# A change to a kernel

A Trainium2 kernel in raw Bass. Each change is traced through the code before it is run; then its result is given, and at the end why.

## The inputs

From the reference program:

~~~python
kernel_name = 'mk_prb_d1_jaxref_r4_b4ee80'
~~~

The reference program's inputs, by name, type and shape:

~~~text
L0_attn_x: float32 [2, 2048, 256]
L0_attn_Wq: float32 [256, 256]
L0_attn_Wk: float32 [256, 256]
L0_attn_Wv: float32 [256, 256]
L0_attn_Wo: float32 [256, 256]
L0_attn_bo: float32 [256]
L0_ffn_router_w: float32 [8, 256]
L0_ffn_expert_w1: float32 [8, 1024, 256]
L0_ffn_expert_w2: float32 [8, 256, 1024]
~~~

## The kernel

This version passes the check below. Parts that the changes do not touch are left out, as marked.

~~~python
from contextlib import ExitStack
import concourse.bass as bass
from concourse import mybir
ALU = mybir.AluOpType
ACT = mybir.ActivationFunctionType
F32 = mybir.dt.float32
F16 = mybir.dt.float16
I32 = mybir.dt.int32
AX = mybir.AxisListType.X
P = 128
B, SEQ, D = 2, 2048, 256
TOK = B * SEQ
NT = TOK // P
NW = SEQ // P
HEADS, LH, DH = 16, 4, 16
GD = (HEADS - LH) * DH
LD = LH * DH
KC = D // P
E, F, TOPK = 8, 1024, 2
FC = F // P
G = 2 * P
NG = (TOK * TOPK + E * (G - 1)) // G
NB = G // P * NG
PAD = P
BIG = 3.0e38
XS, WS, HS, AS = 256.0, 64.0, 16.0, 64.0
QS = 16.0
UN_XW, UN_AW, UN_HW = 1 / (XS * WS), 1 / (AS * WS), 1 / (HS * WS)
CQ, CK, CR, CV = 0, GD, 2 * GD, 2 * GD + E
NTOKC = CV + D
GA, GB = 128, 64
CTX = GA + 1 + GB + 1
VC = LD + CTX
DS = bass.ds
def block_kernel(nc, x, wq, wk, wv, wo, bo, rwt, w1c, w2c, out):
    with ExitStack() as ctx:
        def sb(name, shape, dt=F32):
            return ctx.enter_context(nc.sbuf_tensor(name, shape, dt))
        def sem(name):
            return ctx.enter_context(nc.semaphore(name))
        def pair(name, shape, dt=F32):
            return [sb(f"{name}{b}", shape, dt) for b in range(2)]
        xn_rows = nc.dram_tensor("xn_rows", (TOK + PAD, D), F32).ap()
        w1h, w1l = sb("w1h", [P, E * KC * F], F16), sb("w1l", [P, E * KC * F], F16)
        w2h, w2l = sb("w2h", [P, E * FC * D], F16), sb("w2l", [P, E * FC * D], F16)
        stage = pair("stage", [P, F])
        wtok = [sb(f"wtok{n}", [P, KC, NTOKC], F16) for n in "hl"]
        wqk = [sb(f"wqk{n}", [P, KC, 2, LH, 2, DH], F16) for n in "hl"]
        wout = [sb(f"wout{n}", [P, KC, D], F16) for n in "hl"]
        ident = sb("ident", [P, P])
# ... lines 51 to 55 left out
        xin, xn, xb = pair("xin", [P, D]), pair("xn", [P, D]), pair("xb", [P, D])
# ... lines 57 to 64 left out
        ss, pt = sb("ss", [P, LH, 2 * P]), sb("pt", [P, LH, 2, P])
        spare = pair("spare", [P, LH, 2 * P])
# ... lines 67 to 71 left out
        attn, res = pair("attn", [P, D]), pair("res", [P, D])
        rows_from, rows_to = pair("rows_from", [P, 2], I32), pair("rows_to", [P, 2], I32)
        ath, atl = pair("ath", [P, D], F16), pair("atl", [P, D], F16)
        bank = [ctx.enter_context(nc.psum_tensor(f"bank{n}", [P, 512], F32)) for n in range(8)]
        def view(t, off, *shape, dt=F32):
            n = 1
            for m in shape:
                n *= m
            flat = t[:].rearrange("p a b -> p (a b)") if len(t.shape) == 3 else (
                t[:].rearrange("p a b c -> p (a b c)") if len(t.shape) == 4 else t[:])
            if dt is F16:
                ap = flat[:, off:off + n // 2].bitcast(F16)
            else:
                ap = flat[:, off:off + n]
                if dt is not F32:
                    ap = ap.bitcast(dt)
            names = "abcd"[:len(shape)]
            if len(shape) == 1:
                return ap
            return ap.rearrange(f"p ({' '.join(names)}) -> p {' '.join(names)}",
                                **{c: m for c, m in zip(names[:-1], shape[:-1])})
        small = spare[1]
        c0 = 0
# ... lines 95 to 133 left out
        with nc.Block() as block:
            @block.sync
            def _(sp):
                for b in range(2):
                    sp.dma_start(xin[b][:], x[b * SEQ:b * SEQ + P, :]).then_inc(x_loaded[b], 16)
                for name, w in (("q", wq), ("k", wk), ("v", wv), ("o", wo)):
                    sp.dma_start(wsrc[name], w.rearrange("(k p) n -> p k n", p=P)).then_inc(got_w, 16)
                sp.dma_start(rsrc, rwt.rearrange("(k p) n -> p k n", p=P)).then_inc(got_w, 16)
                sp.dma_start(bias[:], bo.partition_broadcast(P)).then_inc(got_c, 16)
                for m, w in enumerate((w1c, w2c)):
                    sp.dma_start(stage[m][:], w[0:P, :]).then_inc(w_loaded[m], 16)
                sp.wait_ge(zeroed, 1)
                sp.dma_start(xn_rows[TOK:TOK + PAD, :], zero_rows).then_inc(padded, 16)
                sp.dma_start(out[TOK:TOK + PAD, :], zero_rows).then_inc(padded, 16)
                sp.wait_ge(got_c, 16)
                sp.wait_ge(padded, 32)
            @block.gpsimd
            def _(pool):
                pool.memset(ident[:], 0.0).then_inc(pool_const, 1)
                pool.memset(causal[:, 0:2 * P], 0.0).then_inc(pool_const, 1)
                pool.memset(causal[:, 2 * P:3 * P], BIG).then_inc(pool_const, 1)
                pool.memset(ctx_mask[:], 1.0).then_inc(pool_const, 1)
                pool.memset(minus_half[:], -0.5).then_inc(pool_const, 1)
                pool.memset(low_row[:], -QS * UN_XW).then_inc(pool_const, 1)
                pool.wait_ge(pool_const, 6)
                pool.affine_select(out=ident[:], in_=ident[:], compare_op=ALU.not_equal, fill=1.0, base=0,
                                   pattern=[[-1, P]], channel_multiplier=1).then_inc(pool_const, 1)
                pool.affine_select(out=causal[:, P:2 * P], in_=causal[:, P:2 * P], compare_op=ALU.is_ge,
                                   fill=BIG, base=0, pattern=[[-1, P]], channel_multiplier=1).then_inc(pool_const, 1)
                step = 8
                for c0, width in ((0, GA), (GA + 1, GB)):
                    v = ctx_mask[:, c0:c0 + width].rearrange("p (h e) -> p h e", e=DH)
                    for base, mult, sign in ((0, 1, -DH), (DH - 1, -1, DH)):
                        pool.wait_ge(pool_const, step)
                        pool.affine_select(out=v, in_=v, compare_op=ALU.is_ge, fill=0.0, base=base,
                                           pattern=[[sign, width // DH], [0, DH]],
                                           channel_multiplier=mult).then_inc(pool_const, 1)
                        step += 1
                for base, mult, sign in ((-DH, 1, -32), (31, -1, 32)):
                    pool.wait_ge(pool_const, step)
                    pool.affine_select(out=low_row[:, 0:LH], in_=low_row[:, 0:LH], compare_op=ALU.is_ge, fill=0.0,
                                       base=base, pattern=[[sign, LH]], channel_multiplier=mult).then_inc(pool_const, 1)
                    step += 1
                pool.memset(sm["one"], 1.0)
                for name, pattern, base, mult in (("order", [-1, E], E, 0), ("jiota", [1, NG], 0, 0),
                                                  ("pcol", [0, 1], 0, 1), ("tok", [P, NT], -TOK, 1)):
                    ins = pool.iota(sm[name], pattern=[pattern], base=base, channel_multiplier=mult,
                                    allow_small_or_imprecise_dtypes=True)
                ins.then_inc(pool_const, 1)
                pool.wait_ge(s["veps_in"], 1)
                pool.tensor_tensor(rstd[0][:], veps[0][:], minus_half[:], ALU.pow).then_inc(s["rstd_in"], 1)
            @block.scalar
            def _(act):
                act.wait_ge(got_w, 80)
                for dst, src in jobs:
                    act.activation(dst(0), src, ACT.Copy, scale=WS).then_inc(w_hi, 1)
            @block.vector
            def _(dve):
                for b in range(2):
                    dve.memset(kt[b][:], 0.0).then_inc(zeroed, 1)
                    dve.memset(val[b][1][:, 0:LD], 0.0)
                    dve.memset(cum[b][:], 0.0)
                    dve.memset(ke[b][:, GD:D], 0.0)
                    for odd in range(2):
                        dve.memset(val[b][odd][:, LD + GA:LD + GA + 1], 1.0)
                        dve.memset(val[b][odd][:, VC - 1:VC], 1.0)
                dve.wait_ge(x_loaded[0], 16)
                dve.bn_stats(stats[0][:], xin[0][:]).then_inc(s["stats_in"], 1)
                dve.wait_ge(s["stats_in"], 1)
                dve.bn_aggr(mv[0][:], stats[0][:]).then_inc(s["aggregated"], 1)
                dve.wait_ge(s["aggregated"], 1)
                dve.tensor_scalar(veps[0][:], mv[0][:, 1:2], 1e-5, None, ALU.add).then_inc(s["veps_in"], 1)
                dve.wait_ge(s["rstd_in"], 1)
                dve.tensor_scalar(xn[0][:], xin[0][:], mv[0][:, 0:1], rstd[0][:], ALU.subtract,
                                  ALU.mult).then_inc(s["xn_in"], 1)
                for c, (dst, src) in enumerate(jobs):
                    dve.wait_ge(w_hi, c + 1)
                    dve.scalar_tensor_tensor(out=dst(1), in0=src, scalar=WS, in1=dst(0),
                                             op0=ALU.mult, op1=ALU.subtract).then_inc(w_lo, 1)
                dve.wait_ge(pool_const, 14)
                dve.tensor_reduce(low_row[:, LH:LH + 1], low_row[:, 0:LH], AX, ALU.add)
                dve.wait_ge(w_lo, len(jobs))
                for b in range(2):
                    dve.memset(qs[b][:, GD:D], 0.0)
        def stepper(eng, name, first):
            value = eng.alloc_register(name)
            eng.reg_mov(value, first)
            def wait(semaphore, written_out=None):
                if written_out is not None:
                    eng.wait_ge(semaphore, written_out)
                else:
                    eng.wait_ge(semaphore, value)
                    eng.reg_add(value, value, 1)
            return wait
        class Step:
            def __init__(self, eng, i, b, u=None):
                self.eng, self.i, self.b, self.u = eng, i, b, i % 2 if u is None else u
            def has(self, off):
                return not isinstance(self.i, int) or 0 <= 2 * self.i + self.b + off < NT
            def last(self, n):
                return isinstance(self.i, int) and 2 * self.i + self.b == NT + n
            def row(self, off):
                return (self.b + off) % 2
# ... lines 237 to 244 left out
            def wait(self, semaphore, off):
                c = self.b + off + 1
                if isinstance(self.i, int):
                    if 2 * self.i + c > 0:
                        self.eng.wait_ge(semaphore, 2 * self.i + c)
                else:
                    self.eng.wait_ge(semaphore, 2 * self.i + c)
            def wait_dma(self, semaphores, off):
                k = self.window(off) + 1
                if not isinstance(k, int) or k > 0:
                    self.eng.wait_ge(semaphores[self.row(off)], 16 * k)
        HEAD = 4
        def tile_stepper(eng, name, off):
            wait = stepper(eng, name, HEAD + off + 1)
            return lambda semaphore, t: wait(semaphore, 2 * t.i + t.b + off + 1 if isinstance(t.i, int) else None)
        def steps(eng, emit):
            for t in range(HEAD):
                emit(Step(eng, t // 2, t % 2))
            with eng.Fori(HEAD // 4, (NT - 4) // 4) as n:
                for t in range(4):
                    emit(Step(eng, 2 * n + t // 2, t % 2, t // 2))
            for t in range(NT - 4, NT + 3):
                emit(Step(eng, t // 2, t % 2))
        def three(pe, dst, lhs, rhs, chunks):
            terms = [(k, a, c) for k in chunks for a, c in ((0, 0), (0, 1), (1, 0))]
            for n, (k, a, c) in enumerate(terms):
                ins = pe.matmul(dst, lhs(a, k), rhs(c, k), start=(n == 0), stop=(n == len(terms) - 1))
            return ins
        b_xnt, b_tok0, b_tok1, b_s, b_ctx, b_att, b_out = bank[0], bank[1], bank[2], bank[3:5], bank[5], bank[6], bank[7]
        TE = NT * E
# ... lines 275 to 277 left out
        both = view(spare[0], TE, NT, E, dt=F16)
# ... lines 279 to 281 left out
        nbk, nbi, incb, offb = view(xb[0], 0, E), view(xb[0], E, E, dt=I32), view(xb[0], 2 * E, E), view(xb[0], 3 * E, E)
        cmp = view(ss, 0, NG, E)
        CH, MB = 2, 4
# ... lines 285 to 287 left out
        slot_row = view(xn[0], 0, NB, dt=I32)
        slot_gate = view(xn[0], NB, NB)
        expert_of = view(xn[1], 0, NG, dt=I32)
# ... lines 291 to 309 left out
        def route_values(pool):
            val = sm["val"].rearrange("p t c v -> p (t c) v")
            pool.wait_ge(val_in, 1)
            with pool.Fori(0, NT * TOPK // CH // MB) as i:
                for m in range(MB):
# ... lines 315 to 317 left out
                    pool.tensor_tensor(blk_vals[m][:, 0, :, :], onehot_blk[m][:, 0:1, :].to_broadcast([P, 2, NB]),
                                       val[:, col, :].rearrange("p c v -> p (c v)").unsqueeze(2)
                                       .to_broadcast([P, 2, NB]), ALU.mult).then_inc(vals_in, 1)
        def route_act(act):
            act.wait_ge(gate_exp, 1)
# ... lines 323 to 334 left out
        def route_counts(pe):
# ... lines 336 to 339 left out
            pe.matmul(bank[0][:, 0:TE], tri, flat, start=True, stop=True)
            pe.matmul(bank[1][:, 0:TE], ones16, flat, start=True, stop=True).then_inc(counted, 1)
        def route_tables(pe):
            pe.wait_ge(zeros_in, 1)
# ... lines 344 to 355 left out
        done = [0]
        def then(dve, ins):
            done[0] += 1
            ins.then_inc(routed, 1)
            dve.wait_ge(routed, done[0])
        def per_token(ap):
            return ap.unsqueeze(2).to_broadcast([P, NT, E])
        def per_expert(ap):
            return ap.unsqueeze(1).to_broadcast([P, NT, E])
        def route_top2(dve):
# ... lines 366 to 375 left out
            pick(rest, sm["m2"], oh2)
            dve.tensor_tensor(both, oh1, oh2, ALU.add).then_inc(both_in, 1)
            dve.tensor_tensor(sm["dn"], sm["m2"], sm["m1"], ALU.subtract).then_inc(gate_exp, 1)
        def route_slots(dve):
# ... lines 380 to 393 left out
            then(dve, dve.tensor_tensor(rank, bank[0][:, 0:TE].rearrange("p (t e) -> p t e", e=E),
                                   excl.rearrange("p e t -> p t e"), ALU.add))
            then(dve, dve.tensor_scalar(nbi, incl[:, :, NT - 1], float(G - 1), None, ALU.add))
            then(dve, dve.tensor_scalar(nbi, nbi, 8, None, ALU.arith_shift_right))
            then(dve, dve.tensor_copy(nbk, nbi))
            then(dve, dve.tensor_tensor_scan(incb, sm["one"][:, 0:E], nbk, 0.0, ALU.mult, ALU.add))
            then(dve, dve.tensor_tensor(offb, incb, nbk, ALU.subtract))
# ... lines 401 to 434 left out
        with nc.Block() as block:
            @block.sync
            def _(sp):
                def load_x(t, off):
                    sp.dma_start(xin[t.row(off)][:], x[DS(t.first_row(off), P), :]).then_inc(x_loaded[t.row(off)], 16)
                def load_weights(t, off):
                    m, w = t.row(off), (w1c, w2c)[t.row(off)]
                    sp.dma_start(stage[m][:], w[DS(t.window(off) * P, P), :]).then_inc(w_loaded[m], 16)
                def store_xn(t, off):
                    b = t.row(off)
                    t.wait(s["xn_in"], off)
                    sp.dma_start(xn_rows[DS(t.first_row(off), P), :], xn[b][:]).then_inc(xn_stored[b], 16)
                def step(t):
                    if t.has(-3):
                        b = t.row(-3)
                        t.wait(s["res_in"], -3)
                        sp.dma_start(out[DS(t.first_row(-3), P), :], res[b][:]).then_inc(res_stored[b], 16)
                    if t.has(-2):
                        b = t.row(-2)
                        t.wait(s["res_in"], -4)
                        sp.dma_start(xb[b][:], x[DS(t.first_row(-2), P), :]).then_inc(xb_loaded[b], 16)
                    if t.has(1):
                        store_xn(t, 1)
                    if t.has(3):
                        load_x(t, 3)
                    if t.has(2):
                        t.wait(s["stage_lo"], 0)
                        load_weights(t, 2)
                first = Step(sp, 0, 0)
                store_xn(first, 0)
                load_x(first, 2)
                steps(sp, step)
                for b in range(2):
                    sp.wait_ge(xn_stored[b], 16 * NW)
                    sp.wait_ge(res_stored[b], 16 * NW)
            @block.gpsimd
            def _(pool):
                wait_hi = tile_stepper(pool, "hi_value", 0)
                def step(t):
                    if t.has(-1):
                        b = t.row(-1)
                        t.wait(s["kexp_in"], -1)
                        pool.tensor_tensor(ke[b][:, 0:GD], ke[b][:, 0:GD], krelu[b][:], ALU.add).then_inc(s["ke_in"], 1)
                    if t.has(1):
                        rstd_of(t, 1)
                    if t.has(-2):
                        b = t.row(-2)
                        t.wait(s["new_in"], -2)
                        t.wait(s["att_ps"], -2)
                        pool.tensor_tensor(cum[b][:], cum0[b][:], new1[b][:], ALU.add).then_inc(s["cum_in"], 1)
                        if t.last(1):
                            route_constants(pool)
                        t.wait_dma(xb_loaded, -2)
                        pool.tensor_tensor(xb[b][:], xb[b][:], bias[:], ALU.add).then_inc(s["xb_in"], 1)
                    if t.has(0):
                        m = t.row(0)
                        hi, lo = ((w1h, w1l), (w2h, w2l))[m]
                        wait_hi(s["stage_hi"], t)
                        pool.tensor_scalar(stage[m][:], stage[m][:], WS, 1.0, ALU.mult, ALU.mult).then_inc(s["stage_up"], 1)
                        t.wait(s["stage_up"], 0)
                        pool.tensor_tensor(lo[:, DS(t.window(0) * F, F)], stage[m][:], hi[:, DS(t.window(0) * F, F)],
                                           ALU.subtract).then_inc(s["stage_lo"], 1)
                def rstd_of(t, off):
                    b = t.row(off)
                    t.wait(s["veps_in"], off)
                    pool.tensor_tensor(rstd[b][:], veps[b][:], minus_half[:], ALU.pow).then_inc(s["rstd_in"], 1)
                steps(pool, step)
                route_values(pool)
# ... lines 503 to 669 left out
            def _(dve):
# ... lines 671 to 702 left out
                def step(t):
                    if t.has(-3):
# ... lines 705 to 708 left out
                        dve.scalar_tensor_tensor(out=res[b][:], in0=b_out[:, D:2 * D], scalar=UN_AW, in1=xb[b][:],
                                                 op0=ALU.mult, op1=ALU.add).then_inc(s["res_in"], 1)
                    if t.has(0):
                        b = t.row(0)
# ... lines 713 to 732 left out
                    if t.has(-1):
# ... lines 734 to 740 left out
                        t.wait(s["new0_in"], -1)
                        dve.tensor_tensor(cum0[b][:], cum[b][:], new0[b][:], ALU.add).then_inc(s["cum0_in"], 1)
                    if t.has(-2):
                        b = t.row(-2)
# ... lines 745 to 747 left out
                    if t.has(-1):
                        b = t.row(-1)
                        t.wait(s["cum0_in"], -1)
                        dve.tensor_scalar(den[b][:, :, 1], cum0[b][:, GA:CTX:GB + 1], 1e-6, None,
                                          ALU.add).then_inc(s["den_in"], 1)
                    if t.has(1):
                        normed(t, 1)
# ... lines 755 to 792 left out
                    if t.has(0):
                        b = t.row(0)
                        t.wait(s["qexp_in"], 0)
                        dve.tensor_reduce(qsum[b][:], heads(qs[b][:, 0:GD]), AX, ALU.add).then_inc(s["qsum_in"], 1)
                        t.wait(s["qsum_in"], 0)
                        dve.reciprocal(qrec[b][:], qsum[b][:]).then_inc(s["qrec_in"], 1)
# ... lines 799 to 806 left out
                        route_slots(dve)
                steps(dve, step_or_route)
                route_onehots(dve)
        H = G // P
        FQ = FC // 4
        bX, bH, bY = bank[0], bank[1:5], bank[5:7]
        xg = [[xin[0], xin[1]], [xb[0], xb[1]]]
        yg = [[res[0], res[1]], [attn[0], attn[1]]]
        xh = [view(stage[0], m * D, KC, G, dt=F16) for m in range(2)]
        xl = [view(stage[0], (2 + m) * D, KC, G, dt=F16) for m in range(2)]
        hid = [view(buf, q * FQ * G, FQ * G) for buf in (ss, small) for q in range(2)]
        hh, hl = view(pt, 0, FC, G, dt=F16), view(spare[0], 0, FC, G, dt=F16)
        names = ("xgt xgh_in xgl_in h0 h1 h2 h3 hid0 hid1 hid2 hid3 hh0 hh1 hh2 hh3 hl0 hl1 hl2 hl3 "
                 "y_ps0 y_ps1 y_in0 y_in1 from_in to_in").split()
        e = {n: sem("e_" + n) for n in names}
        gathered = [sem(f"gathered{m}") for m in range(2)]
        scattered = [sem(f"scattered{m}") for m in range(2)]
        def groups(run, emit, first=0):
            for j in range(first):
                emit(j // 2, j % 2)
            with run.Fori(first // 2, (NG - 3) // 2) as i:
                for m in range(2):
                    emit(i, m)
            for j in range(NG - 3, NG):
                emit(j // 2, j % 2)
        def upto(i, m, ahead=0):
            return 2 * i + (m + ahead + 3)
        def slot(i, m, ahead):
            return (m + ahead) % 2, i + (m + ahead) // 2
        def beyond(i, m, ahead):
            return isinstance(i, int) and 2 * i + m + ahead >= NG
        def quarter(ap, q):
            return ap[:, q * FQ:(q + 1) * FQ, :].rearrange("p f n -> p (f n)")
        with nc.Block() as block:
            @block.gpsimd
            def _(pool):
                wait_rows = stepper(pool, "rows_value", 1)
                wait_y = [stepper(pool, f"y{h}_value", 3) for h in range(H)]
                def gather(i, m, ahead):
                    if beyond(i, m, ahead):
                        return
                    n, _k = slot(i, m, ahead)
                    pool.wait_ge(e["from_in"], upto(i, m, ahead))
                    wait_rows(e["xgt"])
                    for h in range(H):
                        pool.indirect_dma_start(out=xg[n][h][:], out_offset=None, in_=xn_rows,
                                                in_offset=bass.IndirectOffsetOnAxis(ap=rows_from[n][:, h:h + 1], axis=0))\
                            .then_inc(gathered[n], 16)
                def step(i, m):
                    gather(i, m, 3)
                    n, k = slot(i, m, -1)
                    pool.wait_ge(e["to_in"], upto(i, m))
                    for h in range(H):
                        if h:
                            pool.wait_ge(scattered[m], 16 * (H * i + h))
                        elif not (isinstance(k, int) and k < 0):
                            pool.wait_ge(scattered[n], 16 * (H * k + H))
                        wait_y[h](e[f"y_in{h}"])
                        pool.indirect_dma_start(out=out, in_=yg[m][h][:], in_offset=None, compute_op=ALU.add,
                                                out_offset=bass.IndirectOffsetOnAxis(ap=rows_to[m][:, h:h + 1], axis=0))\
                            .then_inc(scattered[m], 16)
                for n in range(3):
                    gather(0, n, 0)
                groups(pool, step, first=2)
                for m in range(2):
                    pool.wait_ge(scattered[m], 16 * H * ((NG + 1 - m) // 2))
            @block.tensor
            def _(pe):
                for n in ("xgt", "h0", "h1", "h2", "h3", "y_ps0", "y_ps1"):
                    pe.sem_inc(e[n], 2)
                def turn_rows(i, m, ahead):
                    if beyond(i, m, ahead):
                        return
                    n, k = slot(i, m, ahead)
                    pe.wait_ge(gathered[n], 16 * (H * k + H))
                    pe.wait_ge(e["xgl_in"], upto(i, m, ahead - 1))
                    for h in range(H):
                        for c in range(KC):
                            c0 = c * G + h * P
                            ins = pe.transpose(bX[:, c0:c0 + P], xg[n][h][:, c * P:(c + 1) * P], ident[:])
                    ins.then_inc(e["xgt"], 1)
                def first(i, m, ahead, between=lambda: None):
                    if beyond(i, m, ahead):
                        return
                    n, k = slot(i, m, ahead)
                    which = pe.value_load(expert_of[0:1, DS(2 * i + m + ahead, 1)], min_val=0, max_val=E - 1)
                    pe.wait_ge(e["xgl_in"], upto(i, m, ahead))
                    xt = (xh[n], xl[n])
                    for f in range(FC):
                        if f == FC // 2:
                            between()
                        if f % FQ == 0:
                            pe.wait_ge(e[f"hid{f // FQ}"], upto(i, m, ahead - 1))
                        ins = three(pe, bH[f // FQ][:, f % FQ * G:(f % FQ + 1) * G],
                                    lambda a, c: (w1h, w1l)[a][:, DS(which * (KC * F) + (c * F + f * P), P)],
                                    lambda a, c: xt[a][:, c, :], range(KC))
                        if f % FQ == FQ - 1:
                            ins.then_inc(e[f"h{f // FQ}"], 1)
                def step(i, m):
                    first(i, m, 1)
                    turn_rows(i, m, 2)
                    which = pe.value_load(expert_of[0:1, DS(2 * i + m, 1)], min_val=0, max_val=E - 1)
                    for h in range(H):
                        pe.wait_ge(e[f"y_in{h}"], upto(i, m, -1))
                        for f in range(FC):
                            if h == 0 and f % FQ == 0:
                                pe.wait_ge(e[f"hl{f // FQ}"], upto(i, m))
                            for a, c in ((0, 0), (0, 1), (1, 0)):
                                ins = pe.matmul(bY[h][:, 0:D], (hh, hl)[a][:, f, h * P:(h + 1) * P],
                                                (w2h, w2l)[c][:, DS(which * (FC * D) + f * D, D)],
                                                start=(f == a == c == 0), stop=(f == FC - 1 and a == 1))
                        ins.then_inc(e[f"y_ps{h}"], 1)
                turn_rows(0, 0, 0)
                first(0, 0, 0, between=lambda: turn_rows(0, 1, 0))
                groups(pe, step)
            @block.scalar
            def _(act):
                for n in ("xgh_in", "hid0", "hid1", "hid2", "hid3", "hh0", "hh1", "hh2", "hh3"):
                    act.sem_inc(e[n], 2)
                def rows_hi(i, m, ahead):
                    if beyond(i, m, ahead):
                        return
                    n, _k = slot(i, m, ahead)
                    act.wait_ge(e["xgt"], upto(i, m, ahead))
                    act.wait_ge(e["h3"], upto(i, m, ahead - 2))
                    act.activation(xh[n].rearrange("p k n -> p (k n)"), bX[:], ACT.Copy,
                                   scale=XS).then_inc(e["xgh_in"], 1)
                def gelu(i, m, ahead, between=lambda: None):
                    if beyond(i, m, ahead):
                        return
                    for q in range(4):
                        if q == 2:
                            between()
                        act.wait_ge(e[f"h{q}"], upto(i, m, ahead))
                        act.wait_ge(e[f"hl{q}"], upto(i, m, ahead - 1))
                        act.activation(hid[q], bH[q][:], ACT.Gelu, scale=UN_XW).then_inc(e[f"hid{q}"], 1)
                def step(i, m):
                    act.wait_ge(e["y_ps1"], upto(i, m, -1))
                    for q in range(4):
                        act.wait_ge(e[f"hid{q}"], upto(i, m))
                        act.activation(quarter(hh, q), hid[q], ACT.Copy, scale=HS).then_inc(e[f"hh{q}"], 1)
                    gelu(i, m, 1)
                    rows_hi(i, m, 2)
                rows_hi(0, 0, 0)
                gelu(0, 0, 0, between=lambda: rows_hi(0, 1, 0))
                groups(act, step)
            @block.vector
            def _(dve):
                for n in ("xgl_in", "hl0", "hl1", "hl2", "hl3", "y_in0", "y_in1", "from_in", "to_in"):
                    dve.sem_inc(e[n], 2)
                def rows_of(i, m, ahead):
                    if beyond(i, m, ahead):
                        return
                    n, k = slot(i, m, ahead)
                    if not (isinstance(k, int) and k == 0):
                        dve.wait_ge(gathered[n], 16 * H * k)
                    dve.tensor_copy(rows_from[n][:], slot_row[:, DS(4 * i + H * (m + ahead), H)]).then_inc(e["from_in"], 1)
                def rows_lo(i, m, ahead):
                    if beyond(i, m, ahead):
                        return
                    n, _k = slot(i, m, ahead)
                    dve.wait_ge(e["xgh_in"], upto(i, m, ahead))
                    dve.scalar_tensor_tensor(out=xl[n].rearrange("p k n -> p (k n)"), in0=bX[:], scalar=XS,
                                             in1=xh[n].rearrange("p k n -> p (k n)"),
                                             op0=ALU.mult, op1=ALU.subtract).then_inc(e["xgl_in"], 1)
                def step(i, m):
                    for q in range(4):
                        dve.wait_ge(e[f"hh{q}"], upto(i, m))
                        dve.scalar_tensor_tensor(out=quarter(hl, q), in0=hid[q], scalar=HS, in1=quarter(hh, q),
                                                 op0=ALU.mult, op1=ALU.subtract).then_inc(e[f"hl{q}"], 1)
                    rows_of(i, m, 3)
                    if not (isinstance(i, int) and i == 0):
                        dve.wait_ge(scattered[m], 16 * H * i)
                    dve.tensor_copy(rows_to[m][:], slot_row[:, DS(4 * i + H * m, H)]).then_inc(e["to_in"], 1)
                    rows_lo(i, m, 2)
                    for h in range(H):
                        dve.wait_ge(e[f"y_ps{h}"], upto(i, m))
                        dve.tensor_scalar(yg[m][h][:], bY[h][:, 0:D], slot_gate[:, DS(4 * i + (H * m + h), 1)], UN_HW,
                                          ALU.mult, ALU.mult).then_inc(e[f"y_in{h}"], 1)
                for n in range(3):
                    rows_of(0, n, 0)
                rows_lo(0, 0, 0)
                rows_lo(0, 1, 0)
                groups(dve, step, first=2)
def kernel(**inputs):
    import numpy as _np
    import concourse.bacc as _bacc
    from concourse import mybir as _mybir
    from concourse.bass_utils import run_bass_kernel_spmd as _run
    a = {n: _np.asarray(v) for n, v in inputs.items()}
    w1 = a["L0_ffn_expert_w1"].transpose(0, 2, 1)
    w2 = a["L0_ffn_expert_w2"].transpose(0, 2, 1)
    w2 = w2.reshape(E, 2, FC // 2, P, D).transpose(0, 1, 3, 2, 4)
    arrays = {
        "x": a["L0_attn_x"].reshape(TOK, D),
        "wq": a["L0_attn_Wq"], "wk": a["L0_attn_Wk"], "wv": a["L0_attn_Wv"], "wo": a["L0_attn_Wo"],
        "bo": a["L0_attn_bo"],
        "rwt": a["L0_ffn_router_w"].T,
        "w1c": w1.reshape(E * KC * P, F),
        "w2c": w2.reshape(E * 2 * P, FC // 2 * D),
    }
    arrays = {n: _np.ascontiguousarray(v) for n, v in arrays.items()}
    nc = _bacc.Bacc("TRN2", target_bir_lowering=False, num_devices=1)
    args = [nc.dram_tensor(n, v.shape, _mybir.dt.from_np(v.dtype), kind="ExternalInput").ap()
            for n, v in arrays.items()]
    out = nc.dram_tensor("out", (TOK + PAD, D), F32, kind="ExternalOutput").ap()
    block_kernel(nc, *args, out)
    got = _run(nc, [arrays], core_ids=[0]).results[0]["out"]
    return got[:TOK].reshape(B, SEQ, D)
~~~

## The check

Each version is built for the chip and then run in the instruction-level simulator with its race detector on. The run must end, and the outputs must be finite and agree with the reference within bounds. A version can fail by a data race, a semaphore race, a deadlock, NaN or inf, wrong values, a read of memory that it has not written, or a refusal by the build. The simulator fills memory that was never written with NaN and refuses most reads of bytes that still belong to an earlier tile.

## Change 1, to the kernel above

~~~diff
--- before.py
+++ after.py
@@ -18,9 +18,9 @@
 KC = D // P
 E, F, TOPK = 8, 1024, 2
 FC = F // P
-G = 2 * P
+G = P
 NG = (TOK * TOPK + E * (G - 1)) // G
-NB = G // P * NG
+NB = NG
 PAD = P
 BIG = 3.0e38
 XS, WS, HS, AS = 256.0, 64.0, 16.0, 64.0
@@ -394,7 +394,7 @@
             then(dve, dve.tensor_tensor(rank, bank[0][:, 0:TE].rearrange("p (t e) -> p t e", e=E),
                                    excl.rearrange("p e t -> p t e"), ALU.add))
             then(dve, dve.tensor_scalar(nbi, incl[:, :, NT - 1], float(G - 1), None, ALU.add))
-            then(dve, dve.tensor_scalar(nbi, nbi, 8, None, ALU.arith_shift_right))
+            then(dve, dve.tensor_scalar(nbi, nbi, 7, None, ALU.arith_shift_right))
             then(dve, dve.tensor_copy(nbk, nbi))
             then(dve, dve.tensor_tensor_scan(incb, sm["one"][:, 0:E], nbk, 0.0, ALU.mult, ALU.add))
             then(dve, dve.tensor_tensor(offb, incb, nbk, ALU.subtract))
@@ -807,187 +807,195 @@
                         route_slots(dve)
                 steps(dve, step_or_route)
                 route_onehots(dve)
-        H = G // P
-        FQ = FC // 4
-        bX, bH, bY = bank[0], bank[1:5], bank[5:7]
-        xg = [[xin[0], xin[1]], [xb[0], xb[1]]]
-        yg = [[res[0], res[1]], [attn[0], attn[1]]]
-        xh = [view(stage[0], m * D, KC, G, dt=F16) for m in range(2)]
-        xl = [view(stage[0], (2 + m) * D, KC, G, dt=F16) for m in range(2)]
-        hid = [view(buf, q * FQ * G, FQ * G) for buf in (ss, small) for q in range(2)]
-        hh, hl = view(pt, 0, FC, G, dt=F16), view(spare[0], 0, FC, G, dt=F16)
-        names = ("xgt xgh_in xgl_in h0 h1 h2 h3 hid0 hid1 hid2 hid3 hh0 hh1 hh2 hh3 hl0 hl1 hl2 hl3 "
-                 "y_ps0 y_ps1 y_in0 y_in1 from_in to_in").split()
+        FH = FC // 2
+        bX, bH, bY = bank[0], (bank[1:3], bank[3:5]), bank[5:7]
+        xg, yg = [xin[0], xin[1], xb[0], xb[1]], [res[0], res[1], attn[0], attn[1]]
+        row_from = [rows_from[n // 2][:, n % 2:n % 2 + 1] for n in range(4)]
+        row_to = [rows_to[n // 2][:, n % 2:n % 2 + 1] for n in range(4)]
+        xh = [view(stage[0], m * P, KC, G, dt=F16) for m in range(2)]
+        xl = [view(stage[0], (2 + m) * P, KC, G, dt=F16) for m in range(2)]
+        hid = [[view(buf, q * FH * G, FH * G) for q in range(2)] for buf in (ss, small)]
+        hh = [view(pt, m * (FC * G // 2), FC, G, dt=F16) for m in range(2)]
+        hl = [view(spare[0], m * (FC * G // 2), FC, G, dt=F16) for m in range(2)]
+        names = "xgt xgh_in xgl_in h0 h1 hid0 hid1 hh0 hh1 hl0 hl1 y_ps y_in from_in to_in".split()
         e = {n: sem("e_" + n) for n in names}
-        gathered = [sem(f"gathered{m}") for m in range(2)]
-        scattered = [sem(f"scattered{m}") for m in range(2)]
-        def groups(run, emit, first=0):
-            for j in range(first):
-                emit(j // 2, j % 2)
-            with run.Fori(first // 2, (NG - 3) // 2) as i:
-                for m in range(2):
-                    emit(i, m)
-            for j in range(NG - 3, NG):
-                emit(j // 2, j % 2)
-        def upto(i, m, ahead=0):
-            return 2 * i + (m + ahead + 3)
-        def slot(i, m, ahead):
-            return (m + ahead) % 2, i + (m + ahead) // 2
-        def beyond(i, m, ahead):
-            return isinstance(i, int) and 2 * i + m + ahead >= NG
-        def quarter(ap, q):
-            return ap[:, q * FQ:(q + 1) * FQ, :].rearrange("p f n -> p (f n)")
+        gathered = [sem(f"gathered{n}") for n in range(4)]
+        scattered = [sem(f"scattered{n}") for n in range(2)]
+        LEAD = 4
+        class Block:
+            def __init__(self, i, m):
+                self.i, self.m = i, m
+            def at(self, off):
+                return 4 * self.i + (self.m + off)
+            def has(self, off):
+                return not isinstance(self.i, int) or 0 <= self.at(off) < NG
+            def two(self, off):
+                return (self.m + off) % 2
+            def four(self, off):
+                return (self.m + off) % 4
+            def done(self, off):
+                return self.at(off) + (LEAD + 1)
+            def dma_done(self, off):
+                return 16 * (self.i + (self.m + off) // 4 + 1)
+            def dma_done_of_two(self, off):
+                return 16 * (2 * self.i + (self.m + off) // 2 + 1)
+        def blocks(run, emit):
+            for j in range(4):
+                emit(Block(0, j))
+            with run.Fori(1, (NG - 3) // 4) as i:
+                for m in range(4):
+                    emit(Block(i, m))
+            for j in range((NG - 3) // 4 * 4, NG):
+                emit(Block(j // 4, j % 4))
+        def half(ap, q):
+            return ap[:, q * FH:(q + 1) * FH, :].rearrange("p f n -> p (f n)")
         with nc.Block() as block:
             @block.gpsimd
             def _(pool):
-                wait_rows = stepper(pool, "rows_value", 1)
-                wait_y = [stepper(pool, f"y{h}_value", 3) for h in range(H)]
-                def gather(i, m, ahead):
-                    if beyond(i, m, ahead):
+                def gather(k, off):
+                    if not k.has(off):
                         return
-                    n, _k = slot(i, m, ahead)
-                    pool.wait_ge(e["from_in"], upto(i, m, ahead))
-                    wait_rows(e["xgt"])
-                    for h in range(H):
-                        pool.indirect_dma_start(out=xg[n][h][:], out_offset=None, in_=xn_rows,
-                                                in_offset=bass.IndirectOffsetOnAxis(ap=rows_from[n][:, h:h + 1], axis=0))\
-                            .then_inc(gathered[n], 16)
-                def step(i, m):
-                    gather(i, m, 3)
-                    n, k = slot(i, m, -1)
-                    pool.wait_ge(e["to_in"], upto(i, m))
-                    for h in range(H):
-                        if h:
-                            pool.wait_ge(scattered[m], 16 * (H * i + h))
-                        elif not (isinstance(k, int) and k < 0):
-                            pool.wait_ge(scattered[n], 16 * (H * k + H))
-                        wait_y[h](e[f"y_in{h}"])
-                        pool.indirect_dma_start(out=out, in_=yg[m][h][:], in_offset=None, compute_op=ALU.add,
-                                                out_offset=bass.IndirectOffsetOnAxis(ap=rows_to[m][:, h:h + 1], axis=0))\
-                            .then_inc(scattered[m], 16)
+                    n = k.four(off)
+                    pool.wait_ge(e["from_in"], k.done(off))
+                    pool.wait_ge(e["xgt"], k.done(off - 4))
+                    pool.indirect_dma_start(out=xg[n][:], out_offset=None, in_=xn_rows,
+                                            in_offset=bass.IndirectOffsetOnAxis(ap=row_from[n], axis=0))\
+                        .then_inc(gathered[n], 16)
+                def step(k):
+                    gather(k, 3)
+                    n = k.four(0)
+                    pool.wait_ge(e["to_in"], k.done(0))
+                    if k.has(-1):
+                        pool.wait_ge(scattered[k.two(-1)], k.dma_done_of_two(-1))
+                    pool.wait_ge(e["y_in"], k.done(0))
+                    pool.indirect_dma_start(out=out, in_=yg[n][:], in_offset=None, compute_op=ALU.add,
+                                            out_offset=bass.IndirectOffsetOnAxis(ap=row_to[n], axis=0))\
+                        .then_inc(scattered[k.two(0)], 16)
                 for n in range(3):
-                    gather(0, n, 0)
-                groups(pool, step, first=2)
-                for m in range(2):
-                    pool.wait_ge(scattered[m], 16 * H * ((NG + 1 - m) // 2))
+                    gather(Block(0, 0), n)
+                blocks(pool, step)
+                for n in range(2):
+                    pool.wait_ge(scattered[n], 16 * ((NG + 1 - n) // 2))
             @block.tensor
             def _(pe):
-                for n in ("xgt", "h0", "h1", "h2", "h3", "y_ps0", "y_ps1"):
-                    pe.sem_inc(e[n], 2)
-                def turn_rows(i, m, ahead):
-                    if beyond(i, m, ahead):
+                for n in ("xgt", "h0", "h1", "y_ps"):
+                    pe.sem_inc(e[n], LEAD)
+                def turn_rows(k, off):
+                    if not k.has(off):
                         return
-                    n, k = slot(i, m, ahead)
-                    pe.wait_ge(gathered[n], 16 * (H * k + H))
-                    pe.wait_ge(e["xgl_in"], upto(i, m, ahead - 1))
-                    for h in range(H):
-                        for c in range(KC):
-                            c0 = c * G + h * P
-                            ins = pe.transpose(bX[:, c0:c0 + P], xg[n][h][:, c * P:(c + 1) * P], ident[:])
+                    n, m = k.four(off), k.two(off)
+                    pe.wait_ge(gathered[n], k.dma_done(off))
+                    pe.wait_ge(e["xgl_in"], k.done(off - 2))
+                    for c in range(KC):
+                        c0 = m * D + c * P
+                        ins = pe.transpose(bX[:, c0:c0 + P], xg[n][:, c * P:(c + 1) * P], ident[:])
                     ins.then_inc(e["xgt"], 1)
-                def first(i, m, ahead, between=lambda: None):
-                    if beyond(i, m, ahead):
+                def first(k, off):
+                    if not k.has(off):
                         return
-                    n, k = slot(i, m, ahead)
-                    which = pe.value_load(expert_of[0:1, DS(2 * i + m + ahead, 1)], min_val=0, max_val=E - 1)
-                    pe.wait_ge(e["xgl_in"], upto(i, m, ahead))
-                    xt = (xh[n], xl[n])
+                    m = k.two(off)
+                    which = pe.value_load(expert_of[0:1, DS(k.at(off), 1)], min_val=0, max_val=E - 1)
+                    pe.wait_ge(e["xgl_in"], k.done(off))
+                    xt = (xh[m], xl[m])
                     for f in range(FC):
-                        if f == FC // 2:
-                            between()
-                        if f % FQ == 0:
-                            pe.wait_ge(e[f"hid{f // FQ}"], upto(i, m, ahead - 1))
-                        ins = three(pe, bH[f // FQ][:, f % FQ * G:(f % FQ + 1) * G],
+                        q = f // FH
+                        if f % FH == 0:
+                            pe.wait_ge(e[f"hid{q}"], k.done(off - 2))
+                        ins = three(pe, bH[m][q][:, f % FH * G:(f % FH + 1) * G],
                                     lambda a, c: (w1h, w1l)[a][:, DS(which * (KC * F) + (c * F + f * P), P)],
                                     lambda a, c: xt[a][:, c, :], range(KC))
-                        if f % FQ == FQ - 1:
-                            ins.then_inc(e[f"h{f // FQ}"], 1)
-                def step(i, m):
-                    first(i, m, 1)
-                    turn_rows(i, m, 2)
-                    which = pe.value_load(expert_of[0:1, DS(2 * i + m, 1)], min_val=0, max_val=E - 1)
-                    for h in range(H):
-                        pe.wait_ge(e[f"y_in{h}"], upto(i, m, -1))
-                        for f in range(FC):
-                            if h == 0 and f % FQ == 0:
-                                pe.wait_ge(e[f"hl{f // FQ}"], upto(i, m))
-                            for a, c in ((0, 0), (0, 1), (1, 0)):
-                                ins = pe.matmul(bY[h][:, 0:D], (hh, hl)[a][:, f, h * P:(h + 1) * P],
-                                                (w2h, w2l)[c][:, DS(which * (FC * D) + f * D, D)],
-                                                start=(f == a == c == 0), stop=(f == FC - 1 and a == 1))
-                        ins.then_inc(e[f"y_ps{h}"], 1)
-                turn_rows(0, 0, 0)
-                first(0, 0, 0, between=lambda: turn_rows(0, 1, 0))
-                groups(pe, step)
+                        if f % FH == FH - 1:
+                            ins.then_inc(e[f"h{q}"], 1)
+                def second(k):
+                    m = k.two(0)
+                    which = pe.value_load(expert_of[0:1, DS(k.at(0), 1)], min_val=0, max_val=E - 1)
+                    pe.wait_ge(e["y_in"], k.done(-2))
+                    for f in range(FC):
+                        if f % FH == 0:
+                            pe.wait_ge(e[f"hl{f // FH}"], k.done(0))
+                        for a, c in ((0, 0), (0, 1), (1, 0)):
+                            ins = pe.matmul(bY[m][:, 0:D], (hh, hl)[a][m][:, f, :],
+                                            (w2h, w2l)[c][:, DS(which * (FC * D) + f * D, D)],
+                                            start=(f == a == c == 0), stop=(f == FC - 1 and a == 1))
+                    ins.then_inc(e["y_ps"], 1)
+                def step(k):
+                    first(k, 1)
+                    turn_rows(k, 2)
+                    second(k)
+                turn_rows(Block(0, 0), 0)
+                turn_rows(Block(0, 0), 1)
+                first(Block(0, 0), 0)
+                blocks(pe, step)
             @block.scalar
             def _(act):
-                for n in ("xgh_in", "hid0", "hid1", "hid2", "hid3", "hh0", "hh1", "hh2", "hh3"):
-                    act.sem_inc(e[n], 2)
-                def rows_hi(i, m, ahead):
-                    if beyond(i, m, ahead):
+                for n in ("xgh_in", "hid0", "hid1", "hh0", "hh1"):
+                    act.sem_inc(e[n], LEAD)
+                def rows_hi(k, off):
+                    if not k.has(off):
                         return
-                    n, _k = slot(i, m, ahead)
-                    act.wait_ge(e["xgt"], upto(i, m, ahead))
-                    act.wait_ge(e["h3"], upto(i, m, ahead - 2))
-                    act.activation(xh[n].rearrange("p k n -> p (k n)"), bX[:], ACT.Copy,
+                    m = k.two(off)
+                    act.wait_ge(e["xgt"], k.done(off))
+                    act.wait_ge(e["h1"], k.done(off - 2))
+                    act.activation(xh[m].rearrange("p k n -> p (k n)"), bX[:, m * D:(m + 1) * D], ACT.Copy,
                                    scale=XS).then_inc(e["xgh_in"], 1)
-                def gelu(i, m, ahead, between=lambda: None):
-                    if beyond(i, m, ahead):
+                def gelu(k, off):
+                    if not k.has(off):
                         return
-                    for q in range(4):
-                        if q == 2:
-                            between()
-                        act.wait_ge(e[f"h{q}"], upto(i, m, ahead))
-                        act.wait_ge(e[f"hl{q}"], upto(i, m, ahead - 1))
-                        act.activation(hid[q], bH[q][:], ACT.Gelu, scale=UN_XW).then_inc(e[f"hid{q}"], 1)
-                def step(i, m):
-                    act.wait_ge(e["y_ps1"], upto(i, m, -1))
-                    for q in range(4):
-                        act.wait_ge(e[f"hid{q}"], upto(i, m))
-                        act.activation(quarter(hh, q), hid[q], ACT.Copy, scale=HS).then_inc(e[f"hh{q}"], 1)
-                    gelu(i, m, 1)
-                    rows_hi(i, m, 2)
-                rows_hi(0, 0, 0)
-                gelu(0, 0, 0, between=lambda: rows_hi(0, 1, 0))
-                groups(act, step)
+                    m = k.two(off)
+                    for q in range(2):
+                        act.wait_ge(e[f"h{q}"], k.done(off))
+                        act.wait_ge(e[f"hl{q}"], k.done(off - 2))
+                        act.activation(hid[m][q], bH[m][q][:], ACT.Gelu, scale=UN_XW).then_inc(e[f"hid{q}"], 1)
+                def step(k):
+                    m = k.two(0)
+                    act.wait_ge(e["y_ps"], k.done(-2))
+                    for q in range(2):
+                        act.wait_ge(e[f"hid{q}"], k.done(0))
+                        act.activation(half(hh[m], q), hid[m][q], ACT.Copy, scale=HS).then_inc(e[f"hh{q}"], 1)
+                    gelu(k, 1)
+                    rows_hi(k, 2)
+                rows_hi(Block(0, 0), 0)
+                rows_hi(Block(0, 0), 1)
+                gelu(Block(0, 0), 0)
+                blocks(act, step)
             @block.vector
             def _(dve):
-                for n in ("xgl_in", "hl0", "hl1", "hl2", "hl3", "y_in0", "y_in1", "from_in", "to_in"):
-                    dve.sem_inc(e[n], 2)
-                def rows_of(i, m, ahead):
-                    if beyond(i, m, ahead):
+                for n in ("xgl_in", "hl0", "hl1", "y_in", "from_in", "to_in"):
+                    dve.sem_inc(e[n], LEAD)
+                def rows_of(k, off):
+                    if not k.has(off):
                         return
-                    n, k = slot(i, m, ahead)
-                    if not (isinstance(k, int) and k == 0):
-                        dve.wait_ge(gathered[n], 16 * H * k)
-                    dve.tensor_copy(rows_from[n][:], slot_row[:, DS(4 * i + H * (m + ahead), H)]).then_inc(e["from_in"], 1)
-                def rows_lo(i, m, ahead):
-                    if beyond(i, m, ahead):
+                    n = k.four(off)
+                    if k.has(off - 4):
+                        dve.wait_ge(gathered[n], k.dma_done(off - 4))
+                    dve.tensor_copy(row_from[n], slot_row[:, DS(k.at(off), 1)]).then_inc(e["from_in"], 1)
+                def rows_lo(k, off):
+                    if not k.has(off):
                         return
-                    n, _k = slot(i, m, ahead)
-                    dve.wait_ge(e["xgh_in"], upto(i, m, ahead))
-                    dve.scalar_tensor_tensor(out=xl[n].rearrange("p k n -> p (k n)"), in0=bX[:], scalar=XS,
-                                             in1=xh[n].rearrange("p k n -> p (k n)"),
+                    m = k.two(off)
+                    dve.wait_ge(e["xgh_in"], k.done(off))
+                    dve.scalar_tensor_tensor(out=xl[m].rearrange("p k n -> p (k n)"), in0=bX[:, m * D:(m + 1) * D],
+                                             scalar=XS, in1=xh[m].rearrange("p k n -> p (k n)"),
                                              op0=ALU.mult, op1=ALU.subtract).then_inc(e["xgl_in"], 1)
-                def step(i, m):
-                    for q in range(4):
-                        dve.wait_ge(e[f"hh{q}"], upto(i, m))
-                        dve.scalar_tensor_tensor(out=quarter(hl, q), in0=hid[q], scalar=HS, in1=quarter(hh, q),
+                def step(k):
+                    m, n = k.two(0), k.four(0)
+                    for q in range(2):
+                        dve.wait_ge(e[f"hh{q}"], k.done(0))
+                        dve.scalar_tensor_tensor(out=half(hl[m], q), in0=hid[m][q], scalar=HS, in1=half(hh[m], q),
                                                  op0=ALU.mult, op1=ALU.subtract).then_inc(e[f"hl{q}"], 1)
-                    rows_of(i, m, 3)
-                    if not (isinstance(i, int) and i == 0):
-                        dve.wait_ge(scattered[m], 16 * H * i)
-                    dve.tensor_copy(rows_to[m][:], slot_row[:, DS(4 * i + H * m, H)]).then_inc(e["to_in"], 1)
-                    rows_lo(i, m, 2)
-                    for h in range(H):
-                        dve.wait_ge(e[f"y_ps{h}"], upto(i, m))
-                        dve.tensor_scalar(yg[m][h][:], bY[h][:, 0:D], slot_gate[:, DS(4 * i + (H * m + h), 1)], UN_HW,
-                                          ALU.mult, ALU.mult).then_inc(e[f"y_in{h}"], 1)
+                    rows_of(k, 3)
+                    rows_lo(k, 2)
+                    if k.has(-4):
+                        dve.wait_ge(scattered[k.two(-4)], k.dma_done_of_two(-4))
+                    dve.tensor_copy(row_to[n], slot_row[:, DS(k.at(0), 1)]).then_inc(e["to_in"], 1)
+                    dve.wait_ge(e["y_ps"], k.done(0))
+                    dve.tensor_scalar(yg[n][:], bY[m][:, 0:D], slot_gate[:, DS(k.at(0), 1)], UN_HW,
+                                      ALU.mult, ALU.mult).then_inc(e["y_in"], 1)
                 for n in range(3):
-                    rows_of(0, n, 0)
-                rows_lo(0, 0, 0)
-                rows_lo(0, 1, 0)
-                groups(dve, step, first=2)
+                    rows_of(Block(0, 0), n)
+                rows_lo(Block(0, 0), 0)
+                rows_lo(Block(0, 0), 1)
+                blocks(dve, step)
 def kernel(**inputs):
     import numpy as _np
     import concourse.bacc as _bacc
~~~

### Trace

1. The diff, in order.
 - Constants: `G` goes from 256 to 128, and `NB = NG`.
 - `route_slots`: the shift goes from 8 to 7.
 - Expert setup: `bX` is bank 0, `bH` is banks 1-2 and 3-4 by block parity, and `bY` is banks 5-6 by parity. `xg`, `yg`, `row_from` and `row_to` get four slots. `xh`, `xl`, `hid`, `hh` and `hl` get two. There are 14 `e_` semaphores, four `gathered` and two `scattered`.
 - Loop helpers: `Block` and `blocks` replace `groups`, `upto` and `slot`, with `LEAD = 4`.
 - Pool, PE, ACT and DVE bodies are rewritten per 128-row block.

2. Counts. Old NG = (8192 + 2040)//256 = 39 and NB = 78. New NG = (8192 + 1016)//128 = 9208//128 = 71 = NB. The sum of ceil(n_e/128) is at most 71, so every block fits. `nbi` adds 127 and shifts by 7, which is ceil(n/128). `slot_row` plus `slot_gate` take 142 of 256 words in `xn[0]`. `expert_of` takes 71 words in `xn[1]`, and `cmp` takes 568 of 1024 in `ss`. `sm["jiota"]` grows by 32 words inside `small`, and that layout is left out. The rest of `route_slots`, `route_onehots` and `route_tables` is left out too, so the use of G there stays open.

3. Views. `xh[m]` holds 256 fp16 = 128 words, at 0 and 128 of `stage[0]`; `xl` is at 256 and 384. `hh[m]` is 1024 fp16 = 512 words at 0 and 512 of `pt` (1024 words). `hl` does the same in `spare[0]`. `hid[m][q]` is 512 words at 0 and 512 of `ss` or `small`. Nothing overlaps. `bH[m][q]` takes four 128-column results, exactly one bank. `bY[m][:, 0:D]` is half a bank.

4. Loop range. Python emits blocks 0 to 3. `Fori(1, 68//4 = 17)` runs i = 1..16, blocks 4 to 67. The tail is `range(68, 71)`. In the dynamic loop `has` is always true; the furthest use is block 67 with off 3 = 70, which is below 71. The tail skips offsets that reach 71.

5. Compute semaphore values. Each starts with 4, and block b completes value b+5, which is `done`. The smallest wait is gather 0 on `xgt` with done(-4) = 1, met by the initial 4. Gather 4 (step 1) waits xgt >= 5, the transposes of block 0, the last reader of `xg[0]`. At block 40, gather 43 waits xgt >= 44, which is block 39.

6. Gather semaphores. `rows_of` for block 4 waits gathered[0] >= 16, so gather 0 has finished with `row_from[0]`. Pool issues gather 4 only after `from_in` from that copy, so one gather is in flight per semaphore. For block 43, `dma_done(off-4)` gives 16*(10+(3-4)//4+1) = 160: block 39 is the tenth on gathered[3]. That closes it.

7. Scatters. Block 40 (i=10, m=0) waits scattered[1] >= 16*(20-1+1) = 320: block 39 is the twentieth odd block. Every accumulating DMA thus waits for its predecessor. DVE at block 40 waits scattered[0] >= 16*(20-2+1) = 304, and block 36 is the nineteenth even block. This precedes both `row_to` and `yg`. Final waits are 16*36 and 16*35, matching 36 even and 35 odd blocks.

8. Buffer reuse across engines. `rows_hi` for b+2 waits `h1` of b, the last reader of that `xh` and `xl`. `gelu` for b+1 waits `hl` of b-1, which follows both reads of that `hid`. ACT writes `hh[m]` for b after `y_ps` of b-2; DVE writes `hl[m]` after `hh` of b. PE writes `bH` for b+1 after `hid` of b-1 and `bY` for b after `y_in` of b-2. No byte is overwritten early.

9. Could it deadlock? PE step b needs `xgl_in` of b+1, made in DVE step b-1 (or the prologue for 1). Its `turn_rows` for b+2 needs gather b+2, issued at the start of pool step b-1. `second` needs `hl` of b, which DVE makes before it asks for `xgh_in` of b+2. ACT reaches that after `gelu` of b+1, fed by PE's `first`, which precedes `second`. No cycle.

10. Is bank 0 safe now that both parities live in it? The old wait before a transpose was `xgl_in` of the previous block; the new one is `pe.wait_ge(e["xgl_in"], k.done(off - 2))`. In the steady state `step` calls `first(k, 1)` first, and that waits `xgl_in` >= `done(1)`. So when block b+2 is transposed, ACT and DVE have both finished block b+1 in bank 0. The steady state closes.

11. The prologue has no `first` in between: `turn_rows(Block(0, 0), 0)` then `turn_rows(Block(0, 0), 1)`. The second waits gathered[1] >= 16 and xgl_in >= 0+1-2+5 = 4, which `sem_inc` with 4 already gives. ACT's `rows_hi` of block 0 needs only xgt >= 5 and h1 >= 3, so it reads bank 0 columns 0-255 once the first transposes are done. PE may meanwhile write columns 256-511 of bank 0 on all partitions. No semaphore links that read to those writes. The removed `between=lambda: turn_rows(0, 1, 0)` carried that order through xgl_in of block 0.

12. The same place once more: ACT then runs `rows_hi` of block 1 on xgt >= 6 and h1 >= 4, while DVE's `rows_lo` of block 0 needs only xgh_in >= 5. So ACT reads columns 256-511 while DVE may read 0-255 of the same bank. The Trainium skill's PSUM page says that two engines on one bank and quadrant collide even at disjoint columns, reads against reads included, and that accesses must be guarded by bank, not address.

13. Does timing close it? Gather 1 is issued right after gather 0, and may land later than the ACT read. Nothing makes it so, because DMA completion is not ordered with the ACT queue. The bytes themselves are disjoint, so a purely bytewise detector would find nothing.

14. Legality. Transposes write fp32 to PSUM, PE's moving operands are fp16 with 128 columns in `first` and 256 in `second`, and the pool touches no PSUM. `[P, 1]` int32 copies into `row_from` are legal. Semaphores drop from 29 to 20.

15. Weighing. Data flow, counts and slot reuse all close. The open item is the prologue on bank 0, which includes an unordered PE write against an ACT read and an ACT read against a DVE read. It is possible rather than certain in time, and comes before any expert output. The forecast is a PSUM bank conflict, with real doubt whether the detector goes by bank or by byte.

Verdict before the run: it fails with a data race (chance of passing: 50 in 100).

### Result

The version failed with a data race.

~~~text
PsumBankConflict: PSUM bank conflict (core 0): PE WRITE(bank0) and the earlier Activation READ(bank0) both use PSUM bank 0, partitions 0-31, and nothing orders them: the earlier instruction is Activation instruction #655 and engine PE is only synchronized with Activation instructions through #654.
Prior Instruction I-6924 : ACT Activation wait:S[e_h1]>=3 out=[dt.float16@stage0_set:[[2048, 128], [1, 256]]] in=[dt.float32@bank0_set:[[512, 128], [1, 256]], 0, 256, 0] func=ActivationFunctionType.Copy  update:S[e_xgh_in]++1
Current Instruction I-3654 :  PE Matmult wait:S[e_xgl_in]>=4 out=[dt.float32@bank0_set+256:[[512, 128], [1, 128]]] in=[dt.float32@ident_set:[[128, 128], [1, 128]], dt.float32@xin1_set:[[256, 128], [1, 128]]] start_tensor_calc=True stop_tensor_calc=True is_transpose=True tile_size=(128, 128) tile_position=(0, 0) 
~~~

## Trying a fix

Steps 11 and 12 found it: Activation #655, I-6924, is block 0's `rows_hi` with `e_h1`>=3, and I-3654 is block 1's transpose with `e_xgl_in`>=4, a count the initial increment supplies. Both use bank 0; the transpose must wait for block 0's `xgl_in` instead.

~~~diff
--- before.py
+++ after.py
@@ -886,5 +886,5 @@
                     n, m = k.four(off), k.two(off)
                     pe.wait_ge(gathered[n], k.dma_done(off))
-                    pe.wait_ge(e["xgl_in"], k.done(off - 2))
+                    pe.wait_ge(e["xgl_in"], k.done(off - 1))
                     for c in range(KC):
                         c0 = m * D + c * P
~~~

Block 1's transpose now needs `xgl_in` >= 5, which follows both reads of block 0. Its own `xgt` then holds back `rows_hi` of block 1, so the read against read of step 12 closes too. In `step` the new value is `done(1)`, already awaited by `first`. No cycle arises: `rows_lo` of block 0 needs only gather 0, the first transposes and `rows_hi` of block 0. The remaining risk is a hidden fault, chiefly values from the unprinted routing with odd `NB` = 71. Chance of passing: 87 in 100.

The patched version passed the check.

The pass confirms that waiting for the previous block's `xgl_in` clears the reported conflict, and the check finds no second fault; the patched version was not run on a chip. The patch cures the fault. It gives up transposing block 1 in the prologue while block 0 is still being read; in `step` it adds no order. An explicit wait between the two prologue `turn_rows` calls would also do.

## Why change 1 failed

The Trainium skill's PSUM page gives the rule: guard PSUM by bank × quadrant, since disjoint columns of one bank still collide. Before the change both blocks already shared bank 0, but the transpose waited for `upto(i, m, ahead - 1)`. For block 1 that is 3, one above the initial 2, and DVE brings it only when it has finished block 0.

By that page an actual overlap on a chip raises `PSUM_COLLISION` and mostly gives the reader wrong data. Whether the second gather's latency would keep the two apart was not run.

The trace in hindsight. The forecast was right, and step 11 decided it. Two counts are false. Step 1 says "14 `e_` semaphores", but the new `names` string holds 15. Step 14 says "Semaphores drop from 29 to 20", but 15 + 4 + 2 = 21. Step 11 is incomplete in crediting the `between` call: the old transpose's own wait also ordered it, as step 10 says. Step 2's placing of `jiota` "inside `small`" rests on left-out lines. The result settles the doubt in step 15: the detector goes by bank. The message does not name the second pair, in step 12; the patched version orders it too, because block 1's `xgt` now comes after DVE has finished block 0.

To carry over. When two pipeline stages share one PSUM bank, even in separate columns, and a change relaxes a wait that keeps them apart, check every cross-engine pair by bank and quadrant. Start with the prologue, where initial semaphore credits can satisfy the wait.
